# A change to a kernel

A Trainium2 kernel in raw Bass. Each change is traced through the code before it is run; then its result is given, and at the end why.

## The kernel

This version passes the check below.

~~~python
import concourse.bass as bass
from concourse import mybir
from contextlib import ExitStack
def dlrm_tower(nc, ids, dense, tables, ident, w1, b1, w2, b2, w3, out):
    fp32 = mybir.dt.float32
    i32 = mybir.dt.int32
    ALU = mybir.AluOpType
    ACT = mybir.ActivationFunctionType
    P = 128
    TILES = ids.shape[0]
    NT = len(tables)
    NF = NT + 1
    D = dense.shape[2]
    NJ = NF - 1
    HALF_K = 16
    SB = 2 * P
    STEP = 4
    TURNS = TILES // STEP
    N1, N2 = w1.shape[1], w2.shape[1]
    C1, C2 = N1 // P, N2 // P
    PIECES, FILL = pair_pieces(NF)
    ZC = len(FILL)
    GROUPS = (NF + 3) // 4
    PER_TURN = STEP * GROUPS // 2
    GATHERED = 16 * NT
    MOVED = 16 * len(PIECES)
    ctx = ExitStack()
    with ctx:
        def sb(name, shape, dt=fp32):
            return ctx.enter_context(nc.sbuf_tensor(name, shape, dt))
        def sem(name):
            return ctx.enter_context(nc.semaphore(name))
        idx = [sb(f"idx{q}", [P, NT], i32) for q in range(STEP)]
        rows = [sb(f"rows{q}", [P, NF, D]) for q in range(STEP)]
        feats = [sb(f"feats{q}", [D, P, NF]) for q in range(STEP)]
        denseT = [sb(f"denseT{u}", [D, 4, 2, 32]) for u in range(2)]
        gram = [sb(f"gram{u}", [NJ, NJ, SB]) for u in range(2)]
        pairs = [sb(f"pairs{u}", [P, ZC, SB]) for u in range(2)]
        h1 = sb("h1", [P, C1, SB])
        h2 = sb("h2", [P, C2, SB])
        y = sb("y", [1, TILES * P])
        ident_sb = sb("ident_sb", [P, P])
        w1_sb = sb("w1_sb", [P, ZC + 1, N1])
        w2_sb = sb("w2_sb", [P, C1, N2])
        w3_sb = sb("w3_sb", [P, C2])
        b1_sb = sb("b1_sb", [P, C1])
        b2_sb = sb("b2_sb", [P, C2])
        psum = ctx.enter_context(nc.psum_tensor("psum", [P, 8, 512], fp32))
        TP, GP, HP = (0, 1), (2, 3), (4, 5)
        idx_in = [sem(f"idx_in{q}") for q in range(STEP)]
        dense_in = [sem(f"dense_in{q}") for q in range(STEP)]
        gathered = [sem(f"gathered{q}") for q in range(STEP)]
        ident_in = sem("ident_in")
        weights_in = sem("weights_in")
        transposed = [sem(f"transposed{b}") for b in range(2)]
        feats_out = [sem(f"feats_out{b}") for b in range(2)]
        gram_done = [sem(f"gram_done{h}") for h in range(2)]
        gram_out = [sem(f"gram_out{h}") for h in range(2)]
        pairs_in = [sem(f"pairs_in{u}") for u in range(2)]
        mlp_a = sem("mlp_a")
        mlp_b = sem("mlp_b")
        relu_act = sem("relu_act")
        relu_dve = sem("relu_dve")
        y_out = sem("y_out")
        stored = sem("stored")
        tile_begun = sem("tile_begun")
        block = ctx.enter_context(nc.Block())
        def group_bank(q, g):
            return (GROUPS * q + g) % 2
        def groups_upto(q, g, b):
            n = GROUPS * q + g + 1
            return (n + 1) // 2 if b == 0 else n // 2
        @block.sync
        def _(sp):
            def load_tile(i, q, first):
                if not first:
                    sp.wait_ge(gathered[q], GATHERED * i)
                sp.dma_start(idx[q][:, :], ids[4 * i + q, :, :]).then_inc(idx_in[q], 16)
                if not first:
                    b = group_bank(q, GROUPS - 1)
                    sp.wait_ge(transposed[b], PER_TURN * (i - 1) + groups_upto(q, GROUPS - 1, b))
                sp.dma_start(rows[q][:, 0, :], dense[4 * i + q, :, :]).then_inc(dense_in[q], 16)
            def move_pairs(s, u):
                for h in range(2):
                    sp.wait_ge(gram_out[h], 8 * (s + 1))
                for c, p0, n, j0, w in PIECES:
                    sp.dma_start(pairs[u][p0:p0 + n * w, c, :],
                                 gram[u][0:n, j0 - 1:j0 - 1 + w, :]).then_inc(pairs_in[u], 16)
            load_tile(0, 0, True)
            sp.dma_start(ident_sb[:, :], ident).then_inc(ident_in, 16)
            for q in range(1, STEP):
                load_tile(0, q, True)
            sp.dma_start(w1_sb[:, :, :], w1.rearrange("(c p) n -> p c n", p=P)).then_inc(weights_in, 16)
            sp.dma_start(w2_sb[:, :, :], w2.rearrange("(c p) n -> p c n", p=P)).then_inc(weights_in, 16)
            sp.dma_start(w3_sb[:, :], w3).then_inc(weights_in, 16)
            sp.dma_start(b1_sb[:, :], b1).then_inc(weights_in, 16)
            sp.dma_start(b2_sb[:, :], b2).then_inc(weights_in, 16)
            def turn(i, first):
                for u in range(2):
                    if not first:
                        for q in (2 * u, 2 * u + 1):
                            load_tile(i, q, False)
                    if not (first and u == 0):
                        s = 2 * i + u - 1
                        move_pairs(s, 1 - u)
            turn(0, True)
            with sp.Fori(1, TURNS) as i:
                turn(i, False)
            move_pairs(2 * TURNS - 1, 1)
            sp.wait_ge(y_out, 2 * TURNS)
            sp.dma_start(out, y[:, :]).then_inc(stored, 16)
            sp.wait_ge(stored, 16)
        @block.gpsimd
        def _(pool):
            def turn(i, first):
                for q in range(STEP):
                    pool.wait_ge(idx_in[q], 16 * (i + 1))
                    if not first:
                        b = group_bank(q, GROUPS - 1)
                        pool.wait_ge(transposed[b], PER_TURN * (i - 1) + groups_upto(q, GROUPS - 1, b))
                    pool.sem_inc(tile_begun, 1)
                    for f in range(NT):
                        pool.indirect_dma_start(
                            out=rows[q][:, f + 1, :], out_offset=None, in_=tables[f],
                            in_offset=bass.IndirectOffsetOnAxis(ap=idx[q][:, f:f + 1], axis=0),
                        ).then_inc(gathered[q], 16)
            turn(0, True)
            with pool.Fori(1, TURNS) as i:
                turn(i, False)
        def copy_feats(eng, copy, b, q, i, first):
            u, t = q // 2, q % 2
            if not first:
                eng.wait_ge(gram_done[1], 4 * i + q - 3)
            for g in range(GROUPS):
                if group_bank(q, g) != b:
                    continue
                w = min(4, NF - 4 * g)
                eng.wait_ge(transposed[b], PER_TURN * i + groups_upto(q, g, b))
                if g == 0:
                    if not first:
                        eng.wait_ge(mlp_b, 2 * (2 * i + u - 2) + 1)
                    copy(denseT[u][:, :, t, :],
                         psum[:, TP[b], 0:P].rearrange("d (s k) -> d s k", s=4))
                copy(feats[q][:, :, 4 * g:4 * g + w],
                     psum[:, TP[b], 0:w * P].rearrange("d (f n) -> d n f", f=w)).then_inc(feats_out[b], 1)
        def copy_gram(eng, copy, h, q, i, first):
            u, t = q // 2, q % 2
            eng.wait_ge(gram_done[h], 4 * i + q + 1)
            if t == 0 and not first:
                eng.wait_ge(pairs_in[u], MOVED * i)
            dst = gram[u][:, :, :].rearrange("i j (s t h k) -> i j s t h k", s=4, t=2, h=2)
            for s in range(4):
                copy(dst[:, :, s, t, h, :],
                     psum[32 * s:32 * s + NJ, GP[h], 0:HALF_K * NJ].rearrange("i (k j) -> i j k", j=NJ),
                     ).then_inc(gram_out[h], 1)
        @block.scalar
        def _(act):
            def copy(o, x):
                return nc.scalar.activation(o, x, ACT.Copy)
            def relu_layer1(s):
                act.wait_ge(mlp_a, 2 * s + 1)
                for c in range(2):
                    nc.scalar.activation(h1[:, c, :], psum[:, HP[0], c * SB:(c + 1) * SB], ACT.Relu,
                                         bias=b1_sb[:, c:c + 1]).then_inc(relu_act, 1)
            def relu_layer2(s):
                act.wait_ge(mlp_a, 2 * s + 2)
                for c in range(C2):
                    nc.scalar.activation(h2[:, c, :], psum[:, HP[0], c * SB:(c + 1) * SB], ACT.Relu,
                                         bias=b2_sb[:, c:c + 1]).then_inc(relu_act, 1)
            def copy_y(s):
                act.wait_ge(mlp_b, 2 * s + 2)
                copy(y[:, bass.ds(s * SB, SB)], psum[0:1, HP[1], 0:SB]).then_inc(y_out, 1)
            def turn(i, first):
                for u in range(2):
                    mlp = not (first and u == 0)
                    s = 2 * i + u - 1
                    copy_feats(act, copy, 0, 2 * u, i, first)
                    copy_feats(act, copy, 0, 2 * u + 1, i, first)
                    if mlp:
                        relu_layer1(s)
                    copy_gram(act, copy, 0, 2 * u, i, first)
                    if mlp:
                        relu_layer2(s)
                    copy_gram(act, copy, 0, 2 * u + 1, i, first)
                    if mlp:
                        copy_y(s)
            act.wait_ge(weights_in, 16 * 5)
            turn(0, True)
            with act.Fori(1, TURNS) as i:
                turn(i, False)
            relu_layer1(2 * TURNS - 1)
            relu_layer2(2 * TURNS - 1)
            copy_y(2 * TURNS - 1)
        @block.vector
        def _(dve):
            def copy(o, x):
                return nc.vector.tensor_copy(o, x)
            def relu_layer1(s):
                dve.wait_ge(mlp_b, 2 * s + 1)
                for c in range(2, C1):
                    nc.vector.tensor_scalar(h1[:, c, :], psum[:, HP[1], (c - 2) * SB:(c - 1) * SB],
                                            b1_sb[:, c:c + 1], 0.0, ALU.add, ALU.max).then_inc(relu_dve, 1)
            def turn(i, first):
                for u in range(2):
                    copy_feats(dve, copy, 1, 2 * u, i, first)
                    copy_feats(dve, copy, 1, 2 * u + 1, i, first)
                    if not (first and u == 0):
                        relu_layer1(2 * i + u - 1)
                    copy_gram(dve, copy, 1, 2 * u, i, first)
                    copy_gram(dve, copy, 1, 2 * u + 1, i, first)
            dve.wait_ge(weights_in, 16 * 5)
            turn(0, True)
            with dve.Fori(1, TURNS) as i:
                turn(i, False)
            relu_layer1(2 * TURNS - 1)
        @block.tensor
        def _(pe):
            def transposes(i, q, first):
                pe.wait_ge(dense_in[q], 16 * (i + 1))
                pe.wait_ge(gathered[q], GATHERED * (i + 1))
                for g in range(GROUPS):
                    b = group_bank(q, g)
                    used = groups_upto(q, g, b) - 1
                    if not (first and used == 0):
                        pe.wait_ge(feats_out[b], PER_TURN * i + used)
                    for f in range(4 * g, min(4 * g + 4, NF)):
                        last = nc.tensor.transpose(psum[:, TP[b], (f - 4 * g) * P:(f - 4 * g + 1) * P],
                                                   rows[q][:, f, :], ident_sb[:, :])
                    last.then_inc(transposed[b], 1)
            def grams(i, q, first):
                for b in range(2):
                    pe.wait_ge(feats_out[b], PER_TURN * i + groups_upto(q, GROUPS - 1, b))
                for h in range(2):
                    if not (first and q == 0):
                        pe.wait_ge(gram_out[h], 4 * (4 * i + q))
                    for k in range(HALF_K):
                        for s in range(4):
                            n = 32 * s + HALF_K * h + k
                            last = nc.tensor.matmul(psum[32 * s:32 * s + NJ, GP[h], k * NJ:(k + 1) * NJ],
                                                    feats[q][:, n, 0:NJ], feats[q][:, n, 1:NF],
                                                    start=True, stop=True)
                    last.then_inc(gram_done[h], 1)
            def layer1(s, u, uses):
                pe.wait_ge(pairs_in[u], MOVED * uses)
                for half, done in ((0, mlp_a), (1, mlp_b)):
                    if not (isinstance(s, int) and s == 0):
                        pe.wait_ge(relu_act if half == 0 else y_out, 4 * s if half == 0 else s)
                    for c in (2 * half, 2 * half + 1):
                        o = psum[:, HP[half], (c % 2) * SB:(c % 2 + 1) * SB]
                        nc.tensor.matmul(o, w1_sb[:, ZC, c * P:(c + 1) * P],
                                         denseT[u][:, :, :, :].rearrange("d s t k -> d (s t k)"),
                                         start=True, stop=False)
                        for z in range(ZC):
                            last = nc.tensor.matmul(o, w1_sb[0:FILL[z], z, c * P:(c + 1) * P],
                                                    pairs[u][0:FILL[z], z, :],
                                                    start=False, stop=(z == ZC - 1))
                    last.then_inc(done, 1)
            def layer2(s):
                pe.wait_ge(relu_act, 4 * s + 2)
                pe.wait_ge(relu_dve, 2 * s + 2)
                for m in range(C2):
                    for c in range(C1):
                        last = nc.tensor.matmul(psum[:, HP[0], m * SB:(m + 1) * SB],
                                                w2_sb[:, c, m * P:(m + 1) * P], h1[:, c, :],
                                                start=(c == 0), stop=(c == C1 - 1))
                last.then_inc(mlp_a, 1)
            def layer3(s):
                pe.wait_ge(relu_act, 4 * s + 4)
                for m in range(C2):
                    last = nc.tensor.matmul(psum[0:1, HP[1], 0:SB], w3_sb[:, m:m + 1], h2[:, m, :],
                                            start=(m == 0), stop=(m == C2 - 1))
                last.then_inc(mlp_b, 1)
            def turn(i, first):
                for u in range(2):
                    mlp = not (first and u == 0)
                    s = 2 * i + u - 1
                    transposes(i, 2 * u, first)
                    transposes(i, 2 * u + 1, first)
                    if mlp:
                        layer1(s, 1 - u, i + u)
                    grams(i, 2 * u, first)
                    if mlp:
                        layer2(s)
                    grams(i, 2 * u + 1, first)
                    if mlp:
                        layer3(s)
            pe.wait_ge(ident_in, 16)
            pe.wait_ge(weights_in, 16 * 5)
            turn(0, True)
            with pe.Fori(1, TURNS) as i:
                turn(i, False)
            layer1(2 * TURNS - 1, 1, TURNS)
            layer2(2 * TURNS - 1)
            layer3(2 * TURNS - 1)
def pair_pieces(nf):
    sizes, top = [], nf - 1
    while top > 0:
        w = min(3, top)
        sizes.append((top, top - w + 1, w))
        top -= w
    fill, pieces = [], []
    for n, j0, w in sizes:
        c = next((c for c, x in enumerate(fill) if x + n * w <= 128), None)
        if c is None:
            c = len(fill)
            fill.append(0)
        pieces.append((c, fill[c], n, j0, w))
        fill[c] += n * w
    return pieces, fill
def kernel(**inputs):
    import numpy as np
    import concourse.bacc as bacc
    from concourse.bass_utils import run_bass_kernel_spmd
    ids = np.asarray(inputs["ids"])
    dense = np.asarray(inputs["r_dense_features"])
    w1 = np.asarray(inputs["W_top1"])
    batch, nt = ids.shape
    nf, d = nt + 1, dense.shape[1]
    def by_tile(a):
        return a.reshape(batch // 256, 4, 2, 32, -1).transpose(0, 2, 1, 3, 4).reshape(batch // 128, 128, -1)
    pieces, fill = pair_pieces(nf)
    rows = np.full((len(fill) + 1, 128), -1)
    row_of = {(i, j): n for n, (i, j) in enumerate(zip(*np.triu_indices(nf, 1)))}
    for c, p0, n, j0, w in pieces:
        for i in range(n):
            for jj in range(w):
                if i < j0 + jj:
                    rows[c, p0 + w * i + jj] = row_of[i, j0 + jj]
    rows[-1, :d] = len(row_of) + np.arange(d)
    padded = np.concatenate([w1, np.zeros((1, w1.shape[1]), w1.dtype)])
    arrays = {
        "ids": by_tile(ids),
        "dense": by_tile(dense),
        "ident": np.eye(128, dtype=np.float32),
        "w1": padded[rows.ravel()],
        "b1": np.asarray(inputs["b_top1"]).reshape(-1, 128).T,
        "w2": np.asarray(inputs["W_top2"]),
        "b2": np.asarray(inputs["b_top2"]).reshape(-1, 128).T,
        "w3": np.asarray(inputs["W_top3"]).reshape(-1, 128).T,
    }
    for f in range(nt):
        arrays[f"table{f}"] = np.asarray(inputs[f"tbl_{f}"])
    arrays = {k: np.ascontiguousarray(v) for k, v in arrays.items()}
    nc = bacc.Bacc("TRN2", target_bir_lowering=False, num_devices=1)
    ap = {k: nc.dram_tensor(k, v.shape, mybir.dt.from_np(v.dtype), kind="ExternalInput").ap()
          for k, v in arrays.items()}
    out = nc.dram_tensor("out", (1, batch), mybir.dt.float32, kind="ExternalOutput").ap()
    dlrm_tower(nc, ap["ids"], ap["dense"], [ap[f"table{f}"] for f in range(nt)], ap["ident"],
               ap["w1"], ap["b1"], ap["w2"], ap["b2"], ap["w3"], out)
    r = run_bass_kernel_spmd(nc, [arrays], core_ids=[0])
    return r.results[0]["out"].reshape(batch, 1)
~~~

## The check

Each version is built for the chip and then run in the instruction-level simulator with its race detector on. The run must end, and the outputs must be finite and agree with the reference within bounds. A version can fail by a data race, a semaphore race, a deadlock, NaN or inf, wrong values, a read of memory that it has not written, or a refusal by the build. The simulator fills memory that was never written with NaN and refuses most reads of bytes that still belong to an earlier tile.

## Change 1, to the kernel above

~~~diff
--- before.py
+++ after.py
@@ -1,263 +1,323 @@
 import concourse.bass as bass
 from concourse import mybir
 from contextlib import ExitStack
-def dlrm_tower(nc, ids, dense, tables, ident, w1, b1, w2, b2, w3, out):
+NUM_HOT = 8
+def dlrm_tower(nc, ids, dense, tables, ident, hot_ids, hot_tables, hot_rows, pick, w1, b1, w2, b2, w3, out):
     fp32 = mybir.dt.float32
+    fp32r = mybir.dt.float32r
+    fp16 = mybir.dt.float16
     i32 = mybir.dt.int32
     ALU = mybir.AluOpType
     ACT = mybir.ActivationFunctionType
     P = 128
-    TILES = ids.shape[0]
-    NT = len(tables)
-    NF = NT + 1
+    TURNS = ids.shape[0] // 2
+    NC = len(tables)
+    NH = len(hot_tables)
+    NR = NC + 1
+    NF = NR + NH
     D = dense.shape[2]
     NJ = NF - 1
     HALF_K = 16
     SB = 2 * P
-    STEP = 4
-    TURNS = TILES // STEP
+    HP_ROWS, HC = hot_rows.shape
+    SLOTS = 4
     N1, N2 = w1.shape[1], w2.shape[1]
     C1, C2 = N1 // P, N2 // P
     PIECES, FILL = pair_pieces(NF)
     ZC = len(FILL)
-    GROUPS = (NF + 3) // 4
-    PER_TURN = STEP * GROUPS // 2
-    GATHERED = 16 * NT
+    GROUPS = (NR + 3) // 4
+    FRONT = NH // 2 + GROUPS
+    GATHERED = 16 * NC
     MOVED = 16 * len(PIECES)
+    RELUS = C1 + C2
+    assert NH % SLOTS == 0 and C1 == 4 and C2 == 2 and NR + NH == 27
     ctx = ExitStack()
     with ctx:
         def sb(name, shape, dt=fp32):
             return ctx.enter_context(nc.sbuf_tensor(name, shape, dt))
         def sem(name):
             return ctx.enter_context(nc.semaphore(name))
-        idx = [sb(f"idx{q}", [P, NT], i32) for q in range(STEP)]
-        rows = [sb(f"rows{q}", [P, NF, D]) for q in range(STEP)]
-        feats = [sb(f"feats{q}", [D, P, NF]) for q in range(STEP)]
-        denseT = [sb(f"denseT{u}", [D, 4, 2, 32]) for u in range(2)]
-        gram = [sb(f"gram{u}", [NJ, NJ, SB]) for u in range(2)]
-        pairs = [sb(f"pairs{u}", [P, ZC, SB]) for u in range(2)]
+        idx = [sb(f"idx{t}", [P, NC], i32) for t in range(2)]
+        rows = [sb(f"rows{t}", [P, NR, D]) for t in range(2)]
+        feats = sb("feats", [D, 2, P, NF])
+        denseT = sb("denseT", [D, 4, 2, 32])
+        gram = sb("gram", [P, NJ * SB])
+        pairs = sb("pairs", [P, ZC, SB])
         h1 = sb("h1", [P, C1, SB])
         h2 = sb("h2", [P, C2, SB])
-        y = sb("y", [1, TILES * P])
+        y = sb("y", [1, TURNS * SB])
         ident_sb = sb("ident_sb", [P, P])
         w1_sb = sb("w1_sb", [P, ZC + 1, N1])
         w2_sb = sb("w2_sb", [P, C1, N2])
         w3_sb = sb("w3_sb", [P, C2])
         b1_sb = sb("b1_sb", [P, C1])
         b2_sb = sb("b2_sb", [P, C2])
+        hot_hi = sb("hot_hi", [P, NH, HC, D], fp32r)
+        hot_lo = sb("hot_lo", [P, NH, HC, D], fp32r)
+        onehot = [sb(f"onehot{n}", [P, HC, SB], fp32r) for n in range(SLOTS)]
+        hot_rows_sb = sb("hot_rows_sb", [P, HC])
+        hot_ids_sb = sb("hot_ids_sb", [NH, TURNS * SB], fp16)
+        pick_sb = sb("pick_sb", [NH, NH, P], fp16)
+        raw = [gram[0:HP_ROWS, n * HC * D:(n + 1) * HC * D] for n in range(SLOTS)]
+        raw_ids = gram[0:NH, SLOTS * HC * D:SLOTS * HC * D + TURNS * SB].bitcast(i32)
         psum = ctx.enter_context(nc.psum_tensor("psum", [P, 8, 512], fp32))
-        TP, GP, HP = (0, 1), (2, 3), (4, 5)
-        idx_in = [sem(f"idx_in{q}") for q in range(STEP)]
-        dense_in = [sem(f"dense_in{q}") for q in range(STEP)]
-        gathered = [sem(f"gathered{q}") for q in range(STEP)]
-        ident_in = sem("ident_in")
+        FP, GP, HP, IP = (0, 1), (2, 3), (4, 5), (6, 7)
+        idx_in = [sem(f"idx_in{t}") for t in range(2)]
+        dense_in = [sem(f"dense_in{t}") for t in range(2)]
+        gathered = [sem(f"gathered{t}") for t in range(2)]
+        raw_in = [sem(f"raw_in{n}") for n in range(SLOTS)]
+        ids_in = sem("ids_in")
+        consts_in = sem("consts_in")
         weights_in = sem("weights_in")
-        transposed = [sem(f"transposed{b}") for b in range(2)]
-        feats_out = [sem(f"feats_out{b}") for b in range(2)]
+        hot_split = sem("hot_split")
+        ids_cast = sem("ids_cast")
+        spread = sem("spread")
+        compared = sem("compared")
+        front = [sem(f"front{b}") for b in range(2)]
+        front_out = [sem(f"front_out{b}") for b in range(2)]
         gram_done = [sem(f"gram_done{h}") for h in range(2)]
         gram_out = [sem(f"gram_out{h}") for h in range(2)]
-        pairs_in = [sem(f"pairs_in{u}") for u in range(2)]
+        pairs_in = sem("pairs_in")
         mlp_a = sem("mlp_a")
         mlp_b = sem("mlp_b")
-        relu_act = sem("relu_act")
-        relu_dve = sem("relu_dve")
+        relu_out = sem("relu_out")
         y_out = sem("y_out")
         stored = sem("stored")
         tile_begun = sem("tile_begun")
         block = ctx.enter_context(nc.Block())
-        def group_bank(q, g):
-            return (GROUPS * q + g) % 2
-        def groups_upto(q, g, b):
-            n = GROUPS * q + g + 1
-            return (n + 1) // 2 if b == 0 else n // 2
+        def front_use(t, g):
+            n = NH + GROUPS * t + g
+            return n % 2, n // 2 + 1
+        def wait_transposed(eng, s, t):
+            b, n = front_use(t, GROUPS - 1)
+            eng.wait_ge(front[b], FRONT * s + n)
         @block.sync
         def _(sp):
-            def load_tile(i, q, first):
-                if not first:
-                    sp.wait_ge(gathered[q], GATHERED * i)
-                sp.dma_start(idx[q][:, :], ids[4 * i + q, :, :]).then_inc(idx_in[q], 16)
-                if not first:
-                    b = group_bank(q, GROUPS - 1)
-                    sp.wait_ge(transposed[b], PER_TURN * (i - 1) + groups_upto(q, GROUPS - 1, b))
-                sp.dma_start(rows[q][:, 0, :], dense[4 * i + q, :, :]).then_inc(dense_in[q], 16)
-            def move_pairs(s, u):
+            def load_tiles(s):
+                for t in range(2):
+                    sp.wait_ge(gathered[t], GATHERED * s)
+                    sp.dma_start(idx[t][:, :], ids[2 * s + t, :, :]).then_inc(idx_in[t], 16)
+                for t in range(2):
+                    wait_transposed(sp, s - 1, t)
+                    sp.dma_start(rows[t][:, 0, :], dense[2 * s + t, :, :]).then_inc(dense_in[t], 16)
+            def move_pairs(s):
                 for h in range(2):
                     sp.wait_ge(gram_out[h], 8 * (s + 1))
                 for c, p0, n, j0, w in PIECES:
-                    sp.dma_start(pairs[u][p0:p0 + n * w, c, :],
-                                 gram[u][0:n, j0 - 1:j0 - 1 + w, :]).then_inc(pairs_in[u], 16)
-            load_tile(0, 0, True)
-            sp.dma_start(ident_sb[:, :], ident).then_inc(ident_in, 16)
-            for q in range(1, STEP):
-                load_tile(0, q, True)
-            sp.dma_start(w1_sb[:, :, :], w1.rearrange("(c p) n -> p c n", p=P)).then_inc(weights_in, 16)
-            sp.dma_start(w2_sb[:, :, :], w2.rearrange("(c p) n -> p c n", p=P)).then_inc(weights_in, 16)
-            sp.dma_start(w3_sb[:, :], w3).then_inc(weights_in, 16)
-            sp.dma_start(b1_sb[:, :], b1).then_inc(weights_in, 16)
-            sp.dma_start(b2_sb[:, :], b2).then_inc(weights_in, 16)
-            def turn(i, first):
-                for u in range(2):
-                    if not first:
-                        for q in (2 * u, 2 * u + 1):
-                            load_tile(i, q, False)
-                    if not (first and u == 0):
-                        s = 2 * i + u - 1
-                        move_pairs(s, 1 - u)
-            turn(0, True)
-            with sp.Fori(1, TURNS) as i:
-                turn(i, False)
-            move_pairs(2 * TURNS - 1, 1)
-            sp.wait_ge(y_out, 2 * TURNS)
+                    sp.dma_start(pairs[p0:p0 + n * w, c, :],
+                                 gram[0:n, (j0 - 1) * SB:(j0 - 1 + w) * SB].rearrange(
+                                     "i (j b) -> i j b", j=w)).then_inc(pairs_in, 16)
+            for t in range(2):
+                sp.dma_start(idx[t][:, :], ids[t, :, :]).then_inc(idx_in[t], 16)
+            sp.dma_start(raw_ids, hot_ids).then_inc(ids_in, 16)
+            sp.dma_start(pick_sb[:, :, :], pick).then_inc(consts_in, 16)
+            sp.dma_start(hot_rows_sb[0:HP_ROWS, :], hot_rows).then_inc(consts_in, 16)
+            sp.dma_start(ident_sb[:, :], ident).then_inc(consts_in, 16)
+            for f in range(NH):
+                if f >= SLOTS:
+                    sp.wait_ge(hot_split, 2 * (f - SLOTS + 1))
+                sp.dma_start(raw[f % SLOTS], hot_tables[f].rearrange("(p c) d -> p (c d)", c=HC)
+                             ).then_inc(raw_in[f % SLOTS], 16)
+                if f == SLOTS - 1:
+                    for t in range(2):
+                        sp.dma_start(rows[t][:, 0, :], dense[t, :, :]).then_inc(dense_in[t], 16)
+                    sp.dma_start(w1_sb[:, :, :], w1.rearrange("(c p) n -> p c n", p=P)).then_inc(weights_in, 16)
+                    sp.dma_start(w2_sb[:, :, :], w2.rearrange("(c p) n -> p c n", p=P)).then_inc(weights_in, 16)
+                    sp.dma_start(w3_sb[:, :], w3).then_inc(weights_in, 16)
+                    sp.dma_start(b1_sb[:, :], b1).then_inc(weights_in, 16)
+                    sp.dma_start(b2_sb[:, :], b2).then_inc(weights_in, 16)
+            with sp.Fori(1, TURNS) as s:
+                load_tiles(s)
+                move_pairs(s - 1)
+            move_pairs(TURNS - 1)
+            sp.wait_ge(y_out, TURNS)
             sp.dma_start(out, y[:, :]).then_inc(stored, 16)
             sp.wait_ge(stored, 16)
         @block.gpsimd
         def _(pool):
-            def turn(i, first):
-                for q in range(STEP):
-                    pool.wait_ge(idx_in[q], 16 * (i + 1))
+            def turn(s, first):
+                for t in range(2):
+                    pool.wait_ge(idx_in[t], 16 * (s + 1))
                     if not first:
-                        b = group_bank(q, GROUPS - 1)
-                        pool.wait_ge(transposed[b], PER_TURN * (i - 1) + groups_upto(q, GROUPS - 1, b))
+                        wait_transposed(pool, s - 1, t)
                     pool.sem_inc(tile_begun, 1)
-                    for f in range(NT):
+                    for f in range(NC):
                         pool.indirect_dma_start(
-                            out=rows[q][:, f + 1, :], out_offset=None, in_=tables[f],
-                            in_offset=bass.IndirectOffsetOnAxis(ap=idx[q][:, f:f + 1], axis=0),
-                        ).then_inc(gathered[q], 16)
+                            out=rows[t][:, f + 1, :], out_offset=None, in_=tables[f],
+                            in_offset=bass.IndirectOffsetOnAxis(ap=idx[t][:, f:f + 1], axis=0),
+                        ).then_inc(gathered[t], 16)
             turn(0, True)
-            with pool.Fori(1, TURNS) as i:
-                turn(i, False)
-        def copy_feats(eng, copy, b, q, i, first):
-            u, t = q // 2, q % 2
-            if not first:
-                eng.wait_ge(gram_done[1], 4 * i + q - 3)
-            for g in range(GROUPS):
-                if group_bank(q, g) != b:
-                    continue
-                w = min(4, NF - 4 * g)
-                eng.wait_ge(transposed[b], PER_TURN * i + groups_upto(q, g, b))
-                if g == 0:
-                    if not first:
-                        eng.wait_ge(mlp_b, 2 * (2 * i + u - 2) + 1)
-                    copy(denseT[u][:, :, t, :],
-                         psum[:, TP[b], 0:P].rearrange("d (s k) -> d s k", s=4))
-                copy(feats[q][:, :, 4 * g:4 * g + w],
-                     psum[:, TP[b], 0:w * P].rearrange("d (f n) -> d n f", f=w)).then_inc(feats_out[b], 1)
-        def copy_gram(eng, copy, h, q, i, first):
-            u, t = q // 2, q % 2
-            eng.wait_ge(gram_done[h], 4 * i + q + 1)
-            if t == 0 and not first:
-                eng.wait_ge(pairs_in[u], MOVED * i)
-            dst = gram[u][:, :, :].rearrange("i j (s t h k) -> i j s t h k", s=4, t=2, h=2)
-            for s in range(4):
-                copy(dst[:, :, s, t, h, :],
-                     psum[32 * s:32 * s + NJ, GP[h], 0:HALF_K * NJ].rearrange("i (k j) -> i j k", j=NJ),
-                     ).then_inc(gram_out[h], 1)
+            with pool.Fori(1, TURNS) as s:
+                turn(s, False)
+        @block.vector
+        def _(dve):
+            def compare(s, f, first):
+                dve.wait_ge(spread, NH * s + f + 1)
+                if f >= SLOTS:
+                    dve.wait_ge(front[f % 2], FRONT * s + (f - SLOTS) // 2 + 1)
+                elif not first:
+                    dve.wait_ge(front[f % 2], FRONT * (s - 1) + (f + NH - SLOTS) // 2 + 1)
+                ids_b = psum[0:HP_ROWS, IP[f // 2 % 2], (f % 2) * SB:(f % 2 + 1) * SB]
+                nc.vector.tensor_tensor(
+                    onehot[f % SLOTS][0:HP_ROWS, :, :],
+                    ids_b.rearrange("p (o b) -> p o b", o=1).to_broadcast([HP_ROWS, HC, SB]),
+                    hot_rows_sb[0:HP_ROWS, :].rearrange("p (c o) -> p c o", o=1).to_broadcast(
+                        [HP_ROWS, HC, SB]),
+                    ALU.is_equal).then_inc(compared, 1)
+            def split(f):
+                dve.wait_ge(raw_in[f % SLOTS], 16 * (f // SLOTS + 1))
+                hi, lo = (x[0:HP_ROWS, f, :, :].rearrange("p c d -> p (c d)") for x in (hot_hi, hot_lo))
+                nc.vector.tensor_copy(hi, raw[f % SLOTS]).then_inc(hot_split, 1)
+                dve.wait_ge(hot_split, 2 * f + 1)
+                nc.vector.tensor_tensor(lo, raw[f % SLOTS], hi.bitcast(fp32), ALU.subtract).then_inc(hot_split, 1)
+            dve.wait_ge(ids_in, 16)
+            nc.vector.tensor_copy(hot_ids_sb[:, :], raw_ids).then_inc(ids_cast, 1)
+            dve.wait_ge(consts_in, 16 * 3)
+            for f in range(NH):
+                split(f)
+                if f >= SLOTS:
+                    compare(0, f - SLOTS, True)
+            for f in range(SLOTS, NH):
+                compare(0, f, True)
+            with dve.Fori(1, TURNS) as s:
+                for f in range(NH):
+                    compare(s, f, False)
         @block.scalar
         def _(act):
             def copy(o, x):
                 return nc.scalar.activation(o, x, ACT.Copy)
-            def relu_layer1(s):
+            def copy_hot(s, f):
+                act.wait_ge(front[f % 2], FRONT * s + f // 2 + 1)
+                copy(feats[:, :, :, NR + f].rearrange("d t n -> d (t n)"),
+                     psum[:, FP[f % 2], 0:SB]).then_inc(front_out[f % 2], 1)
+            def copy_rows(s, t):
+                for g in range(GROUPS):
+                    w = min(4, NR - 4 * g)
+                    b, n = front_use(t, g)
+                    act.wait_ge(front[b], FRONT * s + n)
+                    if g == 0:
+                        copy(denseT[:, :, t, :], psum[:, FP[b], 0:P].rearrange("d (s k) -> d s k", s=4))
+                    copy(feats[:, t, :, 4 * g:4 * g + w],
+                         psum[:, FP[b], 0:w * P].rearrange("d (f n) -> d n f", f=w)).then_inc(front_out[b], 1)
+            def copy_gram(s, t, first):
+                dst = gram[0:NJ, :].rearrange("i (j s t h k) -> i j s t h k", j=NJ, s=4, t=2, h=2)
+                if t == 0 and not first:
+                    act.wait_ge(pairs_in, MOVED * s)
+                for h in range(2):
+                    act.wait_ge(gram_done[h], 2 * s + t + 1)
+                    for q in range(4):
+                        copy(dst[:, :, q, t, h, :],
+                             psum[32 * q:32 * q + NJ, GP[h], 0:HALF_K * NJ].rearrange(
+                                 "i (k j) -> i j k", j=NJ)).then_inc(gram_out[h], 1)
+            def relu(dst, bias, bank, chunks):
+                for n, c in enumerate(chunks):
+                    nc.scalar.activation(dst[:, c, :], psum[:, bank, n * SB:(n + 1) * SB], ACT.Relu,
+                                         bias=bias[:, c:c + 1]).then_inc(relu_out, 1)
+            def layer1a(s):
                 act.wait_ge(mlp_a, 2 * s + 1)
-                for c in range(2):
-                    nc.scalar.activation(h1[:, c, :], psum[:, HP[0], c * SB:(c + 1) * SB], ACT.Relu,
-                                         bias=b1_sb[:, c:c + 1]).then_inc(relu_act, 1)
-            def relu_layer2(s):
+                relu(h1, b1_sb, HP[0], (0, 1))
+            def layer1b(s):
+                act.wait_ge(mlp_b, 2 * s + 1)
+                relu(h1, b1_sb, HP[1], (2, 3))
+            def layer2(s):
                 act.wait_ge(mlp_a, 2 * s + 2)
-                for c in range(C2):
-                    nc.scalar.activation(h2[:, c, :], psum[:, HP[0], c * SB:(c + 1) * SB], ACT.Relu,
-                                         bias=b2_sb[:, c:c + 1]).then_inc(relu_act, 1)
-            def copy_y(s):
+                relu(h2, b2_sb, HP[0], (0, 1))
+            def layer3(s):
                 act.wait_ge(mlp_b, 2 * s + 2)
                 copy(y[:, bass.ds(s * SB, SB)], psum[0:1, HP[1], 0:SB]).then_inc(y_out, 1)
-            def turn(i, first):
-                for u in range(2):
-                    mlp = not (first and u == 0)
-                    s = 2 * i + u - 1
-                    copy_feats(act, copy, 0, 2 * u, i, first)
-                    copy_feats(act, copy, 0, 2 * u + 1, i, first)
-                    if mlp:
-                        relu_layer1(s)
-                    copy_gram(act, copy, 0, 2 * u, i, first)
-                    if mlp:
-                        relu_layer2(s)
-                    copy_gram(act, copy, 0, 2 * u + 1, i, first)
-                    if mlp:
-                        copy_y(s)
+            def turn(s, first):
+                for f in range(0, 4):
+                    copy_hot(s, f)
+                if not first:
+                    layer1a(s - 1)
+                for f in range(4, 6):
+                    copy_hot(s, f)
+                if not first:
+                    layer1b(s - 1)
+                for f in range(6, NH):
+                    copy_hot(s, f)
+                if not first:
+                    layer2(s - 1)
+                copy_rows(s, 0)
+                if not first:
+                    layer3(s - 1)
+                copy_rows(s, 1)
+                copy_gram(s, 0, first)
+                copy_gram(s, 1, first)
             act.wait_ge(weights_in, 16 * 5)
             turn(0, True)
-            with act.Fori(1, TURNS) as i:
-                turn(i, False)
-            relu_layer1(2 * TURNS - 1)
-            relu_layer2(2 * TURNS - 1)
-            copy_y(2 * TURNS - 1)
-        @block.vector
-        def _(dve):
-            def copy(o, x):
-                return nc.vector.tensor_copy(o, x)
-            def relu_layer1(s):
-                dve.wait_ge(mlp_b, 2 * s + 1)
-                for c in range(2, C1):
-                    nc.vector.tensor_scalar(h1[:, c, :], psum[:, HP[1], (c - 2) * SB:(c - 1) * SB],
-                                            b1_sb[:, c:c + 1], 0.0, ALU.add, ALU.max).then_inc(relu_dve, 1)
-            def turn(i, first):
-                for u in range(2):
-                    copy_feats(dve, copy, 1, 2 * u, i, first)
-                    copy_feats(dve, copy, 1, 2 * u + 1, i, first)
-                    if not (first and u == 0):
-                        relu_layer1(2 * i + u - 1)
-                    copy_gram(dve, copy, 1, 2 * u, i, first)
-                    copy_gram(dve, copy, 1, 2 * u + 1, i, first)
-            dve.wait_ge(weights_in, 16 * 5)
-            turn(0, True)
-            with dve.Fori(1, TURNS) as i:
-                turn(i, False)
-            relu_layer1(2 * TURNS - 1)
+            with act.Fori(1, TURNS) as s:
+                turn(s, False)
+            for layer in (layer1a, layer1b, layer2, layer3):
+                layer(TURNS - 1)
         @block.tensor
         def _(pe):
-            def transposes(i, q, first):
-                pe.wait_ge(dense_in[q], 16 * (i + 1))
-                pe.wait_ge(gathered[q], GATHERED * (i + 1))
+            def spread_ids(s, f):
+                nc.tensor.matmul(psum[0:HP_ROWS, IP[f // 2 % 2], (f % 2) * SB:(f % 2 + 1) * SB],
+                                 pick_sb[:, f, 0:HP_ROWS], hot_ids_sb[:, bass.ds(s * SB, SB)],
+                                 start=True, stop=True).then_inc(spread, 1)
+            def hot(s, f, first, last_turn):
+                if f % 2 == 0:
+                    pe.wait_ge(compared, NH * s + f + 2)
+                if first:
+                    pe.wait_ge(hot_split, 2 * f + 2)
+                b, n = f % 2, f // 2
+                if not (first and n == 0):
+                    pe.wait_ge(front_out[b], FRONT * s + n)
+                for part in (hot_hi, hot_lo):
+                    for c in range(HC):
+                        last = nc.tensor.matmul(psum[:, FP[b], 0:SB], part[0:HP_ROWS, f, c, :],
+                                                onehot[f % SLOTS][0:HP_ROWS, c, :],
+                                                start=(part is hot_hi and c == 0),
+                                                stop=(part is hot_lo and c == HC - 1))
+                last.then_inc(front[b], 1)
+                if f % 2 == 0:
+                    for n in (f + 4, f + 5):
+                        if n < NH:
+                            spread_ids(s, n)
+                        elif not last_turn:
+                            spread_ids(s + 1, n - NH)
+            def transposes(s, t):
+                pe.wait_ge(dense_in[t], 16 * (s + 1))
+                pe.wait_ge(gathered[t], GATHERED * (s + 1))
                 for g in range(GROUPS):
-                    b = group_bank(q, g)
-                    used = groups_upto(q, g, b) - 1
-                    if not (first and used == 0):
-                        pe.wait_ge(feats_out[b], PER_TURN * i + used)
-                    for f in range(4 * g, min(4 * g + 4, NF)):
-                        last = nc.tensor.transpose(psum[:, TP[b], (f - 4 * g) * P:(f - 4 * g + 1) * P],
-                                                   rows[q][:, f, :], ident_sb[:, :])
-                    last.then_inc(transposed[b], 1)
-            def grams(i, q, first):
-                for b in range(2):
-                    pe.wait_ge(feats_out[b], PER_TURN * i + groups_upto(q, GROUPS - 1, b))
+                    b, n = front_use(t, g)
+                    pe.wait_ge(front_out[b], FRONT * s + n - 1)
+                    for f in range(4 * g, min(4 * g + 4, NR)):
+                        last = nc.tensor.transpose(psum[:, FP[b], (f - 4 * g) * P:(f - 4 * g + 1) * P],
+                                                   rows[t][:, f, :], ident_sb[:, :])
+                    last.then_inc(front[b], 1)
+            def grams(s, t, first):
+                for g in (GROUPS - 2, GROUPS - 1):
+                    b, n = front_use(t, g)
+                    pe.wait_ge(front_out[b], FRONT * s + n)
                 for h in range(2):
-                    if not (first and q == 0):
-                        pe.wait_ge(gram_out[h], 4 * (4 * i + q))
+                    if not (first and t == 0):
+                        pe.wait_ge(gram_out[h], 4 * (2 * s + t))
                     for k in range(HALF_K):
-                        for s in range(4):
-                            n = 32 * s + HALF_K * h + k
-                            last = nc.tensor.matmul(psum[32 * s:32 * s + NJ, GP[h], k * NJ:(k + 1) * NJ],
-                                                    feats[q][:, n, 0:NJ], feats[q][:, n, 1:NF],
+                        for q in range(4):
+                            n = 32 * q + HALF_K * h + k
+                            last = nc.tensor.matmul(psum[32 * q:32 * q + NJ, GP[h], k * NJ:(k + 1) * NJ],
+                                                    feats[:, t, n, 0:NJ], feats[:, t, n, 1:NF],
                                                     start=True, stop=True)
                     last.then_inc(gram_done[h], 1)
-            def layer1(s, u, uses):
-                pe.wait_ge(pairs_in[u], MOVED * uses)
-                for half, done in ((0, mlp_a), (1, mlp_b)):
-                    if not (isinstance(s, int) and s == 0):
-                        pe.wait_ge(relu_act if half == 0 else y_out, 4 * s if half == 0 else s)
-                    for c in (2 * half, 2 * half + 1):
-                        o = psum[:, HP[half], (c % 2) * SB:(c % 2 + 1) * SB]
-                        nc.tensor.matmul(o, w1_sb[:, ZC, c * P:(c + 1) * P],
-                                         denseT[u][:, :, :, :].rearrange("d s t k -> d (s t k)"),
-                                         start=True, stop=False)
-                        for z in range(ZC):
-                            last = nc.tensor.matmul(o, w1_sb[0:FILL[z], z, c * P:(c + 1) * P],
-                                                    pairs[u][0:FILL[z], z, :],
-                                                    start=False, stop=(z == ZC - 1))
-                    last.then_inc(done, 1)
+            def layer1(half, done):
+                for c in (2 * half, 2 * half + 1):
+                    o = psum[:, HP[half], (c % 2) * SB:(c % 2 + 1) * SB]
+                    nc.tensor.matmul(o, w1_sb[:, ZC, c * P:(c + 1) * P],
+                                     denseT[:, :, :, :].rearrange("d s t k -> d (s t k)"),
+                                     start=True, stop=False)
+                    for z in range(ZC):
+                        last = nc.tensor.matmul(o, w1_sb[0:FILL[z], z, c * P:(c + 1) * P],
+                                                pairs[0:FILL[z], z, :], start=False, stop=(z == ZC - 1))
+                last.then_inc(done, 1)
+            def layer1a(s):
+                pe.wait_ge(pairs_in, MOVED * (s + 1))
+                layer1(0, mlp_a)
+            def layer1b(s):
+                layer1(1, mlp_b)
             def layer2(s):
-                pe.wait_ge(relu_act, 4 * s + 2)
-                pe.wait_ge(relu_dve, 2 * s + 2)
+                pe.wait_ge(relu_out, RELUS * s + C1)
                 for m in range(C2):
                     for c in range(C1):
                         last = nc.tensor.matmul(psum[:, HP[0], m * SB:(m + 1) * SB],
@@ -265,33 +325,49 @@
                                                 start=(c == 0), stop=(c == C1 - 1))
                 last.then_inc(mlp_a, 1)
             def layer3(s):
-                pe.wait_ge(relu_act, 4 * s + 4)
+                pe.wait_ge(relu_out, RELUS * (s + 1))
                 for m in range(C2):
                     last = nc.tensor.matmul(psum[0:1, HP[1], 0:SB], w3_sb[:, m:m + 1], h2[:, m, :],
                                             start=(m == 0), stop=(m == C2 - 1))
                 last.then_inc(mlp_b, 1)
-            def turn(i, first):
-                for u in range(2):
-                    mlp = not (first and u == 0)
-                    s = 2 * i + u - 1
-                    transposes(i, 2 * u, first)
-                    transposes(i, 2 * u + 1, first)
-                    if mlp:
-                        layer1(s, 1 - u, i + u)
-                    grams(i, 2 * u, first)
-                    if mlp:
-                        layer2(s)
-                    grams(i, 2 * u + 1, first)
-                    if mlp:
-                        layer3(s)
-            pe.wait_ge(ident_in, 16)
+            def turn(s, first, last_turn, prev_used):
+                for f in range(0, 4):
+                    hot(s, f, first, last_turn)
+                if not first:
+                    if prev_used:
+                        pe.wait_ge(relu_out, RELUS * (s - 1))
+                    layer1a(s - 1)
+                for f in range(4, 6):
+                    hot(s, f, first, last_turn)
+                if not first:
+                    if prev_used:
+                        pe.wait_ge(y_out, s - 1)
+                    layer1b(s - 1)
+                for f in range(6, NH):
+                    hot(s, f, first, last_turn)
+                if not first:
+                    layer2(s - 1)
+                transposes(s, 0)
+                if not first:
+                    layer3(s - 1)
+                transposes(s, 1)
+                grams(s, 0, first)
+                grams(s, 1, first)
+            pe.wait_ge(consts_in, 16 * 3)
+            pe.wait_ge(ids_cast, 1)
+            for f in range(4):
+                spread_ids(0, f)
+            turn(0, True, False, False)
             pe.wait_ge(weights_in, 16 * 5)
-            turn(0, True)
-            with pe.Fori(1, TURNS) as i:
-                turn(i, False)
-            layer1(2 * TURNS - 1, 1, TURNS)
-            layer2(2 * TURNS - 1)
-            layer3(2 * TURNS - 1)
+            with pe.Fori(1, TURNS - 1) as s:
+                turn(s, False, False, True)
+            turn(TURNS - 1, False, True, True)
+            pe.wait_ge(relu_out, RELUS * (TURNS - 1))
+            layer1a(TURNS - 1)
+            pe.wait_ge(y_out, TURNS - 1)
+            layer1b(TURNS - 1)
+            layer2(TURNS - 1)
+            layer3(TURNS - 1)
 def pair_pieces(nf):
     sizes, top = [], nf - 1
     while top > 0:
@@ -314,8 +390,12 @@
     ids = np.asarray(inputs["ids"])
     dense = np.asarray(inputs["r_dense_features"])
     w1 = np.asarray(inputs["W_top1"])
-    batch, nt = ids.shape
-    nf, d = nt + 1, dense.shape[1]
+    tables = [np.asarray(inputs[f"tbl_{f}"]) for f in range(ids.shape[1])]
+    batch, d = dense.shape
+    nf = len(tables) + 1
+    hot = [f for f, x in enumerate(tables) if x.shape[0] == 1000][:NUM_HOT]
+    cold = [f for f in range(len(tables)) if f not in hot]
+    order = [0] + [f + 1 for f in cold + hot]
     def by_tile(a):
         return a.reshape(batch // 256, 4, 2, 32, -1).transpose(0, 2, 1, 3, 4).reshape(batch // 128, 128, -1)
     pieces, fill = pair_pieces(nf)
@@ -323,29 +403,34 @@
     row_of = {(i, j): n for n, (i, j) in enumerate(zip(*np.triu_indices(nf, 1)))}
     for c, p0, n, j0, w in pieces:
         for i in range(n):
-            for jj in range(w):
-                if i < j0 + jj:
-                    rows[c, p0 + w * i + jj] = row_of[i, j0 + jj]
+            for j in range(j0, j0 + w):
+                if i < j:
+                    rows[c, p0 + w * i + j - j0] = row_of[tuple(sorted((order[i], order[j])))]
     rows[-1, :d] = len(row_of) + np.arange(d)
     padded = np.concatenate([w1, np.zeros((1, w1.shape[1]), w1.dtype)])
+    by_tiles = by_tile(ids)
     arrays = {
-        "ids": by_tile(ids),
+        "ids": by_tiles[:, :, cold],
         "dense": by_tile(dense),
         "ident": np.eye(128, dtype=np.float32),
+        "hot_ids": by_tiles[:, :, hot].transpose(2, 0, 1).reshape(len(hot), batch),
+        "hot_rows": np.arange(1000, dtype=np.float32).reshape(125, 8),
+        "pick": np.repeat(np.eye(len(hot), dtype=np.float16)[:, :, None], 128, axis=2),
         "w1": padded[rows.ravel()],
         "b1": np.asarray(inputs["b_top1"]).reshape(-1, 128).T,
         "w2": np.asarray(inputs["W_top2"]),
         "b2": np.asarray(inputs["b_top2"]).reshape(-1, 128).T,
         "w3": np.asarray(inputs["W_top3"]).reshape(-1, 128).T,
     }
-    for f in range(nt):
-        arrays[f"table{f}"] = np.asarray(inputs[f"tbl_{f}"])
+    for f, x in enumerate(tables):
+        arrays[f"table{f}"] = x
     arrays = {k: np.ascontiguousarray(v) for k, v in arrays.items()}
     nc = bacc.Bacc("TRN2", target_bir_lowering=False, num_devices=1)
     ap = {k: nc.dram_tensor(k, v.shape, mybir.dt.from_np(v.dtype), kind="ExternalInput").ap()
           for k, v in arrays.items()}
     out = nc.dram_tensor("out", (1, batch), mybir.dt.float32, kind="ExternalOutput").ap()
-    dlrm_tower(nc, ap["ids"], ap["dense"], [ap[f"table{f}"] for f in range(nt)], ap["ident"],
+    dlrm_tower(nc, ap["ids"], ap["dense"], [ap[f"table{f}"] for f in cold], ap["ident"], ap["hot_ids"],
+               [ap[f"table{f}"] for f in hot], ap["hot_rows"], ap["pick"],
                ap["w1"], ap["b1"], ap["w2"], ap["b2"], ap["w3"], out)
     r = run_bass_kernel_spmd(nc, [arrays], core_ids=[0])
     return r.results[0]["out"].reshape(batch, 1)
~~~

### Trace

1. Hunks in the diff's order.
 - Signature, constants: `NUM_HOT = 8`, fp32r and fp16, `NR`, `FRONT`, `RELUS`.
 - SBUF: `idx`/`rows` 2 deep, single `feats`, `denseT`, `gram`, `pairs`; new `hot_hi`, `hot_lo`, `onehot` (4 slots), `hot_rows_sb`, `hot_ids_sb`, `pick_sb`; `raw` and `raw_ids` alias `gram`.
 - PSUM: `FP` 0,1; `GP` 2,3; `HP` 4,5; `IP` 6,7.
 - Semaphores: `raw_in`, `ids_in`, `consts_in`, `hot_split`, `ids_cast`, `spread`, `compared`, `front`, `front_out`, `relu_out`.
 - sync: new loads, one super-tile per turn. gpsimd: 18 tables. vector: `compare`, `split`. scalar: all copies out of PSUM and relus. tensor: `spread_ids`, `hot`, rearranged turn.
 - Host: cold/hot `order`, `hot_ids`, `hot_rows`, `pick`.

2. Constants. 27 features are asserted, so NC=18, NR=19, GROUPS=5, FRONT=4+5=9. Front uses per turn are 8 hot plus 10 row groups, 18 in all, 9 per bank. `front_use(1,4)` gives n=17: bank 1, count 9. It agrees.

3. Does SBUF fit? D is 128, since `w1_sb[:, ZC, ...]` contracts 128 rows with `denseT`. The pieces fill 124, 120, 117, 15, so ZC=4. Bytes per partition: idx 144, rows 19456, feats 27648, denseT 1024, gram 26624, pairs 4096, h1 4096, h2 2048, ident 512, w1 10240, w2 4096, small ones 32, hot 65536, onehot 32768, hot_rows 32, pick 2048: 200400. `y` and `hot_ids_sb` add 6 bytes per batch row. The batch is not printed; at 2048 this gives 212688 of about 212992. The `gram` alias ends at column 4096+2048=6144 of 6656 there. The fit is thin but positive.

4. Are the hot operands right? `hot_rows[p,c]` is 8p+c, and the table view `(p c) d` puts row 8p+c at the same place. Ids below 1000 are exact in fp16. `pick[k,f,p]` is 1 only at k=f, so the spread writes id f on 125 partitions. The compare has one PSUM input and one SBUF input, within the PSUM limit the Trainium skill gives for VectorE. High and low parts restore the value. Column t*128+n matches `feats[:, t, n, NR + f]`. `order` maps pairs back by sorted index. Legality of fp32r here: all matmul operands are written as fp32r by VectorE; nothing printed objects.

5. Can `gram` be overwritten while `raw` is in use? Slot f is reloaded after `hot_split` 2*(f-3): f=4 waits 2, f=7 waits 8, both ops of the slot's previous split. `copy_gram(0,...)` follows `gram_done`, which follows `hot(0,7)`, which waited for `hot_split` 16; `ids_cast` was awaited by PE first. Closed.

6. One-hot slots: compare(s,5) waits `front[1]` 9s+1, which is hot(s,1). For the next turn, compare(s,0) waits 9(s-1)+3, which is hot(s-1,4), the last reader of slot 0. Closed by those lines.

7. Front banks: hot(s,2) waits `front_out[0]` 9s+1; transposes wait 9s+n-1; both count the previous user of that bank. `feats` and `denseT` are rewritten only after `front` from instructions issued behind grams(s-1) and layer1b(s-1), and the skill states that matmuls complete in program order. HP: layer1a(s-1) waits `relu_out` 6(s-1), layer2 waits 6s'+4, layer3 6(s'+1), layer1b waits `y_out`. At s=1 the waits are for 0, harmless. `gram_out` 4*(2s+t), `pairs_in` MOVED*s and move_pairs' 8(s+1) agree with the increments.

8. Deadlock? hot(0,0) needs compared 2, which needs splits 4 and 5, which need raw loads 4 and 5, which need splits 0 and 1: progress. compare(0,4) needs spread 5, issued behind hot(0,0). sync's load_tiles(s) needs transposes(s-1), which do not need move_pairs(s-1). The weights are issued at f=3, and ScalarE passes. No cycle.

9. The IP banks. `IP[f // 2 % 2]` puts ids 0,1 in bank 6, 2,3 in bank 7, 4,5 in bank 6, 6,7 in bank 7, each pair at columns 0–255 and 256–511. Is a bank rewritten too early? spread(4) and spread(5) follow hot(s,0)'s wait `compared` 8s+2, so compares 0 and 1 have read bank 6. That direction closes.

10. The other direction: is the whole pair written when the first compare reads? The wait is `dve.wait_ge(spread, NH * s + f + 1)`. For s=0, f=4 it is 5, met by spread(4) alone. PE issues spread(5) directly behind it into bank 6, columns 256–511, on the same partitions 0–124. compare(0,4)'s other wait, `front[0]` 1, is met by hot(0,0), issued before both spreads. No line orders compare 4 after spread 5.

11. Can timing hide it? At s=0 VectorE still has splits 6, 7 and compares 2, 3 ahead, so it usually arrives late. At the turn boundary the margin shrinks: compare(s+1,0) waits for `front[0]` 9s+3, hot(s,4), and for spread 8(s+1)+1. hot(s,4) can stand behind layer1a, so VectorE may already be waiting; it is then released by spread(s+1,0) while PE streams spread(s+1,1) into the same bank 6. The pair wait on the PE side (`f + 2`) guards only reuse.

12. Is this a fault with disjoint columns? The Trainium skill's PSUM page says TensorE writing and VectorE reading one bank × quadrant at once raises a collision even at disjoint columns, and that guarding must be by bank × quadrant. All four quadrants are shared here. The unordered pair recurs for f=0,2,4,6 in every turn.

13. Weighing. Values, counts, aliasing and progress close; SBUF is thin. The one open pair is spread(f+1)'s write against compare(f)'s read in banks 6 and 7, which no wait orders. If the detector judges only by overlapping bytes, the kernel would get by; judged by bank, it fails there first. The forecast is a PSUM bank conflict reported as a data race.

Verdict before the run: it fails with a data race (chance of passing: 30 in 100).

### Result

The version failed with a data race.

~~~text
PsumBankConflict: PSUM bank conflict (core 0): DVE READ(psum) and the earlier PE WRITE(psum) both use PSUM bank 6, partitions 0-31, and nothing orders them: the earlier instruction is PE instruction #2 and engine DVE is only synchronized with PE instructions through #1.
Prior Instruction I-712 :  PE Matmult out=[dt.float32@psum_set+3328:[[4096, 125], [1, 256]]] in=[dt.float16@hot_ids_sb_set:[[2048, 8], [1, 256]], dt.float16@pick_sb_set+128:[[1024, 8], [1, 125]]] start_tensor_calc=True stop_tensor_calc=True tile_size=(32, 128) tile_position=(0, 0)  update:S[spread]++1
Current Instruction I-422 : DVE TensorTensor wait:S[spread]>=1 out=[dt.float32r@onehot0_set:[[2048, 125], [1, 2048]]] in=[dt.float32@psum_set+3072:[[4096, 125], [0, 8], [1, 256]], dt.float32@hot_rows_sb_set:[[8, 125], [1, 8], [0, 256]]] op=AluOpType.is_equal  update:S[compared]++1
~~~

## Trying a fix

Step 10 found this fault. Here it strikes at f=0: compare(0,0), I-422, waits for `spread` 1 and reads bank 6 from 3072, while I-712, PE instruction #2, is spread(0,1) writing at 3328. Every compare must await both spreads of its bank.

~~~diff
--- before.py
+++ after.py
@@ -153,5 +153,5 @@
         def _(dve):
             def compare(s, f, first):
-                dve.wait_ge(spread, NH * s + f + 1)
+                dve.wait_ge(spread, NH * s + f // 2 * 2 + 2)
                 if f >= SLOTS:
                     dve.wait_ge(front[f % 2], FRONT * s + (f - SLOTS) // 2 + 1)
~~~

Each even compare now waits for its odd neighbour's spread; odd thresholds stay. spread(s,5) follows hot(s,0), which needs only compares 0 and 1, and spread(s+1,1) follows hot(s,4), which needs compares 4 and 5, so no cycle arises. PE's `compared` waits already guard reuse of each bank. The other banks are read only after whole groups. What remains is a hidden fault in the thin SBUF total, fp32r operands or values. Chance of passing: 86 in 100.

The patched version passed the check.

The run confirms that waiting for both spreads of a bank removes the conflict and that no second fault stops the check; the patched version was not run on a chip. It cures the fault, since each even compare now shares its bank with no pending spread. Given up is the overlap of an even compare with the next spread. The odd compares keep their counts.

## Why change 1 failed

The deciding rule is in the Trainium skill's PSUM page: order two engines by bank and quadrant, not by address. That page reports `PSUM_COLLISION`, and mostly wrong data for colliding readers, even at disjoint columns, so a run on a chip can end in that error and with wrong values when the two accesses overlap in time. At the named pair overlap is unlikely, because splits 0 to 4 precede it on VectorE; later turns lack that delay. Before the change, `last.then_inc(...)` counted a bank only after its whole group.

The trace in hindsight. Step 10 decided it, working through f=4 of the first turn; the run caught the same pattern earlier, at f=0, which step 12 had listed. The result settles step 13's doubt whether the detector judges by bank or by overlapping bytes: the flagged columns are disjoint. The `[2048, 8]` pattern of `hot_ids_sb` confirms the batch of 2048 assumed in step 3, so its 212688 bytes stand, and the patched version builds with the same buffers. Step 4's legality of fp32r rested on nothing printed; the patched version's pass settles it for this check.

To carry over. When two matmuls fill halves of one PSUM bank and another engine reads the first half, check that the reader's wait count covers the second write too, as well as the wait that guards reuse.
